# A change to a kernel

A Trainium2 kernel in raw Bass. Each change is traced through the code before it is run; then its result is given, and at the end why.

## The inputs

From the reference program:

~~~python
kernel_name = 'mk_flamingo_gated_d2_seqx_r4_5ebe53'
~~~

The reference program's inputs, by name, type and shape:

~~~text
x: float32 [4, 512, 512]
itok_BxS_13_99985: int32 [4, 512]
ctx_2048: float32 [4, 512, 512]
g_xattn: float32 [2]
g_ffn: float32 [2]
L0_ffn_SU_ug: float32 [512]
L0_ffn_SU_dp: float32 [2048]
L0_ffn_Wscale_ug: float32 [4096]
L0_ffn_Wscale_dp: float32 [512]
L0_ffn_W_up: float32 [2048, 512]
L0_ffn_W_gate: float32 [2048, 512]
L0_ffn_W_down: float32 [512, 2048]
L1_xattn_w: float32 [512]
L1_xattn_u: float32 [512]
L1_ffn_gate_w: float32 [512, 8]
L1_ffn_w1: float32 [8, 512, 448]
L1_ffn_w2: float32 [8, 448, 512]
L1_ffn_w3: float32 [8, 512, 448]
L1_ffn_sw1: float32 [512, 448]
L1_ffn_sw2: float32 [448, 512]
L1_ffn_sw3: float32 [512, 448]
L1_ffn_expert_bias: float32 [8]
~~~

## The kernel

This version passes the check below. Parts that the changes do not touch are left out, as marked.

~~~python
import concourse.bass as bass
from concourse import mybir
from contextlib import ExitStack
ALU = mybir.AluOpType
ACT = mybir.ActivationFunctionType
AX = mybir.AxisListType
F32 = mybir.dt.float32
F32R = mybir.dt.float32r
I32 = mybir.dt.int32
P = 128
D = 512
DC = D // P
TOK = 2048
TT = TOK // P
EPS = 1e-5
E0 = 4
VOCAB = 25000
# ... lines 18 to 21 left out
NJ = F0 // FB
NB = 4
# ... lines 24 to 26 left out
NU = NB * DC
BIG = 34.0
LOWEST = -1.0e38
KEY_T, VALUE_T, BACK_T = (0, 2, 4, 6), (1, 3, 5, 7), (3, 5, 6, 8)
E1 = 8
HID = 448
HC = 4
HF = HID // P
HR = HID - HF * P
# ... lines 36 to 41 stand in the diff
    ("up", 5), ("router", 8), ("up", 6), ("router", 9), ("up", 7), ("router", 10), ("up", 8), ("router", 11),
    ("up", 9), ("up", 10), ("router", 12), ("router", 13), ("router", 14), ("router", 15)] + [("up", t) for t in range(11, TT)]
NTURN = len(TURNS)
MORE = NTURN - TT
# ... lines 46 to 52 stand in the diff
            wkv_w, wkv_u, gate_w, w1, w2, w3, sw1, sw2, sw3, expert_bias, consts, out):
    es = ExitStack()
    with es:
        def sem(name):
            return es.enter_context(nc.semaphore(name))
        bank = [es.enter_context(nc.psum_tensor(f"bank{i}", [P, 512], F32)) for i in range(8)]
        xs1_dram = nc.dram_tensor("xs1_sorted", (NT1 * P, D), F32).ap()
        y1_dram = nc.dram_tensor("y1_all", ((TT + NT1) * P, D), F32).ap()
# ... lines 61 to 64 left out
        def keep(name, shape, dt=F32):
            t = nc.alloc_sbuf_tensor_at(name, shape, dt, offset=top[0])
            size = 4
            for n in shape[1:]:
                size *= n
            top[0] += (size + 31) // 32 * 32
            return t
        cst = keep("cst", [P, C_W])
        gates = keep("gates", [P, 4])
        zero = keep("zero", [P, P])
        reset = keep("reset", [P, E1, TT])
        slot = keep("slot", [P, TT], I32)
        gates_raw = keep("gates_raw", [P, 4])
        tab = keep("tab", [P, T_ROWS])
        wrow = keep("wrow", [P, D])
        stats = keep("stats", [P, TT, 6])
        mv = keep("mv", [P, TT, 2])
        vare = keep("vare", [P, TT])
        rstd = keep("rstd", [P, TT])
        xres = keep("xres", [P, TT, D])
        negm = keep("negm", [P, TT])
        nmr = keep("nmr", [P, TT])
# ... lines 87 to 93 stand in the diff
        def place(name, shape, at, dt=F32):
            return nc.alloc_sbuf_tensor_at(name, shape, dt, offset=ground + at)
        def run(at, *parts):
            made = []
            for part in parts:
                made.append(place(part[0], part[1], at, part[2] if len(part) > 2 else F32))
                size = 4
                for n in part[1][1:]:
                    size *= n
                at += (size + 31) // 32 * 32
            return made
        KB = 1024
        RING, DOWN, WD16, WN, X_A, X_B, HIDDEN, XNB, WKV = (
            0, 32 * KB, 48 * KB, 80 * KB, 94464, 94464 + 16 * KB, 94464 + 32 * KB, 94464 + 44 * KB, 94464 + 46 * KB)
        W_AT = 3840
        xs0, xs1, xh0, xh1, xl0, xl1, sg0, sg1, mid0, mid1, hh0, hh1, hl0, hl1, ysb0, ysb1 = run(
            RING, ("xs0", [P, D]), ("xs1", [P, D]), ("xh0", [P, DC, P], F32R), ("xh1", [P, DC, P], F32R),
# ... lines 111 to 115 left out
        tab_in = place("tab_in", [T_ROWS, P], RING + 30 * KB)
        nat = place("nat", [P, 2, DC, D], DOWN)
        nat_late = place("nat_late", [P, 2, DC, D], WD16 + 16 * KB)
        nat_at = [nat[:, 0, :, :], nat[:, 1, :, :], nat_late[:, 0, :, :], nat_late[:, 1, :, :]]
        xg = place("xg", [P, 4, D], WD16)
        lane = place("lane", [P, TT, P], WD16 + 8 * KB, F32R)
        mark = place("mark", [P, TT, 2, NT0], RING, F32R)
        seen = place("seen", [P, TT, NT0], RING + 4 * KB)
        wh = place("wh", [P, E0 * DC, D], X_A, F32R)
        wl = place("wl", [P, E0 * DC, D], X_A + 32 * KB, F32R)
        wdn, tok_raw, tok_sb, ge, mask = run(
# ... lines 127 to 141 left out
        xd = [place(f"xd{i}", [P, DC, 512], (X_A, X_B)[i]) for i in range(2)]
        bs0, bs1, bhh0, bhh1, bhl0, bhl1 = run(
# ... lines 144 to 146 left out
        xnb = place("xnb", [P, 4, P], XNB)
        yg = [place(f"yg{i}", [P, D], WKV + 2 * KB * i) for i in range(4)]
        xnf = place("xnf", [P, 4, D], WKV + 8 * KB)
        xnc, vT, ce0, ce1, cev, cnum, cd, co, cp, cq = run(
# ... lines 151 to 153 left out
        cy_b = place("cy_b", [P, 512], RING)
        W = place("W", [P, 2, 2, W_W], W_AT, F32R)
        Wh, Wl = W[:, :, 0, :], W[:, :, 1, :]
        wst0, xsd0, xsd1, dxh0, dxl0, dxh1, dxl1, dxr0, dxr1, row4, row5, dsg, dmid0, dmid1, dhh0, dhh1, dhl0, dhl1, dys0, dys1 = run(
# ... lines 158 to 163 left out
        dmid, dhh, dhl, dys = (dmid0, dmid1), (dhh0, dhh1), (dhl0, dhl1), (dys0, dys1)
        wst1, wst2, row, sel1, mask1, upto1, before1, base1, nt1, tend1, tst1, tex1, tex1_i, tend1_i, slf, slw, slr, rsc = run(
            WKV, ("wst1", [P, 2048]), ("wst2", [P, 2048]), ("row", [P, 4, D]), ("sel1", [P, TT, E1]), ("mask1", [P, E1, TT]),
            ("upto1", [P, E1, TT]), ("before1", [P, E1, TT]), ("base1", [P, E1 * TT + E1]), ("nt1", [P, E1]), ("tend1", [P, E1]), ("tst1", [P, E1]), ("tex1", [P, 48]),
            ("tex1_i", [P, 48], I32), ("tend1_i", [P, E1], I32), ("slf", [P, 2, TT]), ("slw", [P, 2, TT], I32),
            ("slr", [P, 2, TT], I32), ("rsc", [P, 2, TT]))
        rows_at = [row[:, i, :] for i in range(4)] + [row4[:, :], row5[:, :]] + [place(f"row{6 + i}", [P, D], X_A + (20 + 2 * i) * KB)[:, :] for i in range(2)]
        wst = (wst0, wst1, wst2)
        prob, pb, best, bix, bixf, tmp8, sel0, red = run(
            RING, ("prob", [P, TT, E1]), ("pb", [P, TT, E1]), ("best", [P, TT, 8]), ("bix", [P, TT, 8], mybir.dt.uint32),
            ("bixf", [P, TT, 8]), ("tmp8", [P, TT, E1]), ("sel0", [P, TT, E1]), ("red", [P, TT]))
# ... lines 175 to 181 stand in the diff
        s_cst = sem("s_cst")
        s_ch = sem("s_ch")
        s_gl = sem("s_gl")
        s_x = [sem(f"s_xin{i}") for i in range(4)]
        s_ctx = [sem(f"s_ctx{i}") for i in range(E0)]
# ... lines 187 to 214 left out
        s_yg = [sem(f"s_yg{i}") for i in range(4)]
        s_x1 = sem("s_x1")
        s_out = sem("s_out")
# ... lines 218 to 258 left out
        s_cna = sem("s_cna")
# ... lines 260 to 280 left out
        s_dy = sem("s_dy")
        s_dst = [sem(f"s_dst{i}") for i in range(2)]
# ... lines 283 to 292 left out
        s_rank1 = sem("s_rank1")
        s_slot1 = sem("s_slot1")
        s_row = sem("s_row")
        s_rsc = [sem(f"s_rsc{i}") for i in range(8)]
        s_dxr = sem("s_dxr")
        s_shl = sem("s_shl")
        s_sha = sem("s_sha")
        s_x4 = sem("s_x4")
        x_v = x.rearrange("b (i p) d -> p (b i) d", p=P)
        out_v = out.rearrange("b (i p) d -> p (b i) d", p=P)
# ... lines 303 to 309 left out
        def wait(eng, s, v):
            if not isinstance(v, int) or v > 0:
                eng.wait_ge(s, v)
# ... lines 313 to 335 left out
        def _(sp):
            sp.dma_start(cst[:, 0:C_H], consts[:, 0:C_H]).then_inc(s_cst, 16)
# ... lines 338 to 344 left out
            sp.dma_start(cst[:, C_H:C_W], consts[:, C_H:C_W]).then_inc(s_ch, 16)
            for i in range(4):
                sp.wait_ge(s_xg[i], 16)
            for q in range(4):
                sp.dma_start(xres[:, 4 * q:4 * q + 4, :], x_v[:, 4 * q:4 * q + 4, :]).then_inc(s_x[q], 16)
# ... lines 350 to 394 left out
            sp.dma_start(bias8[:, :], expert_bias.rearrange("(a n) -> a n", a=1).broadcast_to([P, E1])).then_inc(s_b8, 16)
# ... lines 396 to 399 left out
            def store(t):
                sp.wait_ge(s_dy, t + 1)
                sp.dma_start(y1_dram[t * P:(t + 1) * P, :], dys[t % 2][:, :]).then_inc(s_dst[t % 2], 16)
            for t in range(TT - 2):
                store(t)
            for i in range(8):
                sp.wait_ge(s_rsc[i], 16 * 2 * TT // 8)
# ... lines 407 to 412 left out
            for i in range(2):
                sp.wait_ge(s_dst[i], 16 * TT // 2)
            sp.wait_ge(s_zeroed, 16 * 5)
            for t in range(TT + 2, TT + NT1 - 2):
                if t % 2 == 0 and t <= TT + 2 * TT:
                    wait(sp, s_sha, (t - TT - 2) // 2)
                    sp.dma_start(row[:, 0, :], y1_dram[(t - TT - 2) // 2 * P:((t - TT - 2) // 2 + 1) * P, :]).then_inc(s_shl, 16)
                load(t + 2)
# ... lines 421 to 430 stand in the diff
            pool.memset(zero[:, :], 0.0).then_inc(s_zero, 1)
            def inv_std(n, q):
                pool.wait_ge(s_var, NT0 + n + 1)
                pool.tensor_tensor(rstd[:, 4 * q:4 * q + 4], vare[:, 4 * q:4 * q + 4],
                                   cst[:, C_HALF:C_HALF + 4], ALU.pow).then_inc(s_rstd, 1)
            def offset(n, q):
                pool.wait_ge(s_rstd, NT0 + n + 1)
                pool.tensor_tensor(nmr[:, 4 * q:4 * q + 4], negm[:, 4 * q:4 * q + 4], rstd[:, 4 * q:4 * q + 4], ALU.mult).then_inc(s_nmr, 1)
            def gather(t):
                wait(pool, s_xn, t - 3)
                pool.indirect_dma_start(xg[:, t % 4, :], None, x_rows,
                                        bass.IndirectOffsetOnAxis(ap=from_i[:, t:t + 1], axis=0)).then_inc(s_xg[t % 4], 16)
# ... lines 443 to 445 left out
            for t in range(NT0):
                pool.wait_ge(s_var, t + 1)
                pool.tensor_tensor(rs0[:, t % 4:t % 4 + 1], va0[:, t % 4:t % 4 + 1], cst[:, C_HALF:C_HALF + 1], ALU.pow).then_inc(s_rstd, 1)
# ... lines 449 to 452 left out
            for q in range(NB):
                for i in range(4 * q, 4 * q + 4):
# ... lines 455 to 458 left out
                    pool.indirect_dma_start(yg[i % 4][:, :], None, y_dram,
                                            bass.IndirectOffsetOnAxis(ap=slot[:, i:i + 1], axis=0))\
                        .then_inc(s_yg[i % 4], 16)
# ... lines 462 to 473 left out
            def w_raw(idx, p):
                pool.dma_start(w_rows(p, (HID, HID, D)[p]), w_part(idx, p)).then_inc(s_wst[p], 16)
# ... lines 476 to 478 left out
            def w_high(idx, p, slot):
                pool.dma_start(w_place(Wh, slot, p, (HID, HID, D)[p]), w_part(idx, p)).then_inc(s_whi[p], 16)
            def w_low(idx, p, slot):
                width = (HID, HID, D)[p]
                pool.wait_ge(s_wst[p], 16 * idx)
                pool.wait_ge(s_whi[p], 16 * (idx + 1))
                pool.tensor_tensor(w_place(Wl, slot, p, width), w_rows(p, width), f32(w_place(Wh, slot, p, width)), ALU.subtract)\
                    .then_inc((s_w13, s_w13, s_w2)[p], 1)
                if p < 2:
                    pool.wait_ge(s_w13, 2 * idx + p + 1)
                else:
                    pool.wait_ge(s_w2, idx + 1)
# ... lines 491 to 498 left out
            def shared_low(p):
                if p == 0:
                    pool.wait_ge(s_wsh, 32)
                    pool.wait_ge(s_gwhi, 16)
                    pool.tensor_tensor(w_place(Wl, 1, 0, G_W)[:, :, HID:G_W], w_rows(0, G_W)[:, :, HID:G_W],
                                       f32(w_place(Wh, 1, 0, G_W))[:, :, HID:G_W], ALU.subtract).then_inc(s_gwlow, 1)
# ... lines 505 to 508 left out
                pool.tensor_tensor(w_place(Wl, 1, p, width), w_rows(p, width, 0), f32(w_place(Wh, 1, p, width)), ALU.subtract)\
# ... lines 510 to 514 left out
            def w_cut(idx, p, slot):
                width = (HID, HID, D)[p]
                pool.wait_ge(s_wst[p], 16 * idx)
                alone(idx)
                pool.tensor_copy(w_place(Wh, slot, p, width), w_rows(p, width)).then_inc(s_wcut, 1)
            def w_low_of(idx, p, slot):
                width = (HID, HID, D)[p]
                pool.wait_ge(s_wcut, 3 * idx - 2 + p)
                pool.tensor_tensor(w_place(Wl, slot, p, width), w_rows(p, width), f32(w_place(Wh, slot, p, width)), ALU.subtract)\
                    .then_inc((s_w13, s_w13, s_w2)[p], 1)
                if p < 2:
# ... lines 526 to 546 stand in the diff
                else:
                    pool.wait_ge(s_cn, n)
                c = n % DC
                pool.dma_start(vT[:, :], ctx_v[:, n // DC, c, :]).then_inc(s_vn, 16)
            def limit(n):
                pool.wait_ge(s_cf, n + 1)
                wait(pool, s_cd, n - 1)
                pool.tensor_scalar(ce[n % 2][:, 2, :], cd[:, :], wlim[:, n % DC:n % DC + 1], None, ALU.min).then_inc(s_cm, 1)
            def numerator(n):
                pool.wait_ge(s_cn, n + 1)
                pool.tensor_tensor(cnum[:, :], cnum[:, :], cp[:, 0:512], ALU.add).then_inc(s_cna, 1)
            def quotient(n):
                pool.wait_ge(s_cna, n + 1)
                pool.wait_ge(s_cd, n + 1)
                wait(pool, s_cr, n)
                pool.tensor_tensor(c_out(n)[:, :], cnum[:, :], ce[n % 2][:, 2, :], ALU.mult).then_inc(s_cy, 1)
            pool.wait_ge(s_zero, 1)
            values(0)
            for b in range(1, NB):
# ... lines 566 to 571 left out
                for c in range(DC):
# ... lines 573 to 577 left out
                    if b == 1 and c < 3:
                        pool.dma_start(xs1_dram.rearrange("(q p r) (a d) -> q p (r a) d", p=P, q=3, d=P)[c],
                                       zero[:, :].unsqueeze(1).broadcast_to([P, NT1 // 3 * DC, P])).then_inc(s_zeroed, 16)
                    if b == 2 and c < 2:
                        pool.dma_start(y1_dram[(TT + E1 - 1) * P:, :].rearrange("(q p r) (a d) -> q p (r a) d", p=P, q=2, d=P)[c],
                                       zero[:, :].unsqueeze(1).broadcast_to([P, TT * DC, P])).then_inc(s_zeroed, 16)
# ... lines 584 to 591 left out
            pool.memset(pace[:, :], 0.0).then_inc(s_zero, 1)
# ... lines 593 to 616 left out
            pool.wait_ge(s_co, NU)
            for p in range(1, 3):
                w_raw(1, p)
# ... lines 620 to 624 left out
            for p in range(3):
                w_raw(2, p)
            pool.wait_ge(s_slot1, 1)
            for t in range(TT):
                for k in range(2):
                    n = 2 * t + k
                    pool.wait_ge(s_row, n + 1)
# ... lines 632 to 661 stand in the diff
            act.dma_start(gates_raw[:, 0:2], g_xattn.rearrange("(a n) -> a n", a=1).broadcast_to([P, 2])).then_inc(s_gl, 16)
            act.dma_start(gates_raw[:, 2:4], g_ffn.rearrange("(a n) -> a n", a=1).broadcast_to([P, 2])).then_inc(s_gl, 16)
            act.wait_ge(s_gl, 32)
            act.activation(gates[:, :], gates_raw[:, :], ACT.Tanh).then_inc(s_gate, 1)
            for j in range(E0 * DC):
                act.wait_ge(s_ctx[j // DC], 16)
                act.activation(wh[:, j, :], nat_at[j // DC][:, j % DC, :], ACT.Copy).then_inc(s_wh, 1)
            act.dma_start(wrow[:, :], wscale_dp.rearrange("(a n) -> a n", a=1).broadcast_to([P, D])).then_inc(s_wrow, 16)
            def x_high(t):
                act.wait_ge(s_xT, t + 1)
                wait(act, s_up, t - 1)
                act.activation(xh[t % 2][:, :, :].rearrange("p k n -> p (k n)"), bank[0][:, :], ACT.Copy).then_inc(s_xh, 1)
            x_high(0)
            for t in range(NT0 + 2):
# ... lines 676 to 681 left out
                if 1 <= t <= NT0:
                    act.wait_ge(s_mT, t)
                    wait(act, s_down, t - 2)
                    act.activation(hh[(t - 1) % 2][:, :, :].rearrange("p k n -> p (k n)"), bank[1][:, :], ACT.Copy).then_inc(s_hh, 1)
                if t >= 2:
                    act.wait_ge(s_down, t - 1)
                    wait(act, s_yst[t % 2], 16 * (t // 2 - 1))
                    act.activation(ysb[t % 2][:, :], bank[4 + t % 2][:, :], ACT.Copy).then_inc(s_y, 1)
                if t == 3:
                    act.wait_ge(s_tabT, 2)
                    act.activation(tab[:, :], bank[6][:, 0:T_ROWS], ACT.Copy).then_inc(s_tabc, 1)
                    act.wait_ge(s_tabc, 1)
                    act.mul(tab[:, T_SUG:T_SDP], tab[:, T_SUG:T_SDP], float(D) ** -0.5).then_inc(s_tabc, 1)
                    act.mul(tab[:, T_SDP:T_WUP], tab[:, T_SDP:T_WUP], float(F0) ** -0.5).then_inc(s_tabc, 1)
                    act.wait_ge(s_wrow, 16)
                    act.mul(wrow[:, :], wrow[:, :], gates[:, 2:3]).then_inc(s_tabc, 1)
            def turn_high(b, c, bk):
                act.wait_ge(s_bT, DC * b + c + 1)
                act.mul(xq[b % 2][:, c, :], bank[bk][:, :], tab[:, T_SUG + c:T_SUG + c + 1]).then_inc(s_bTh, 1)
            def mixed_high(b, c, bk):
                act.wait_ge(s_bq, 2 * b + 2)
                act.wait_ge(s_hx, DC * b + c + 1)
                act.activation(xTh[b % 2][:, c, :], bank[bk][:, :], ACT.Copy).then_inc(s_hxh, 1)
            def gu_high(j, m):
                for i in range(2):
                    act.wait_ge(s_wn[m], 16 * (j + 1))
                    wait(act, s_kept[j % 2], 16 * 3 * (j // 2))
                    act.activation(G[:, j % 2, i, 0, m, :, :], wn[m][:, DC * i:DC * i + DC, :], ACT.Copy).then_inc(s_ghi, 1)
            def down_high(j):
                for f in range(2):
                    act.wait_ge(s_wdt, 2 * j + f + 1)
                    wait(act, s_kept[j % 2], 16 * 3 * (j // 2))
                    act.activation(DN[:, j % 2, f, 0, :], wdt[:, f, :], ACT.Copy).then_inc(s_wdh, 1)
# ... lines 715 to 719 left out
            def hidden_high(g):
                act.wait_ge(s_bh, g + 1)
                wait(act, s_bd, g - 1)
                act.activation(bhh[g % 2][:, :], bs[g % 2][:, :], ACT.Copy).then_inc(s_bhh, 1)
# ... lines 724 to 728 left out
            def c_norm(n):
# ... lines 730 to 732 left out
                for i in range(4):
                    t = 4 * b + i
                    last = act.activation(xnc[:, i, :], xres[:, t, c * P:(c + 1) * P], ACT.Identity,
                                          bias=nmr[:, t:t + 1], scale=rstd[:, t:t + 1])
                last.then_inc(s_cxn, 1)
# ... lines 738 to 744 left out
            def w16(n):
                act.wait_ge(s_w16, n + 1)
                act.activation(wd16[:, :, 32 * n:32 * n + 32],
                               bank[6 + n % 2][:, :].rearrange("p (n c) -> p c n", c=FC), ACT.Copy).then_inc(s_w16c, 1)
# ... lines 749 to 765 left out
            for g in range(NG):
# ... lines 767 to 786 left out
                else:
# ... lines 788 to 797 left out
                    if step_at(k, 2) is not None:
                        spread(DC * (b - 1) + step_at(k, 2))
                    if step_at(k, 4) is not None and step_at(k, 4) < DC - 1:
# ... lines 801 to 805 left out
            def d_x(q, par, ups):
                act.wait_ge(s_dxT, q + 1)
                wait(act, s_dup, ups)
                act.activation(dxh[par][:, :, :].rearrange("p k n -> p (k n)"), bank[0][:, :], ACT.Copy).then_inc(s_dxh, 1)
# ... lines 810 to 814 left out
            def d_x_router(t):
# ... lines 816 to 818 left out
                act.activation(dxr[t % 2][:, :, :].rearrange("p k n -> p (k n)"), bank[0][:, :], ACT.Copy).then_inc(s_dxr, 1)
# ... lines 820 to 823 left out
                act.activation(dsg[:, :], bank[2][:, 0:HID], ACT.Silu).then_inc(s_dsg, 1)
            def d_hid(t):
                act.wait_ge(s_dmT, t + 1)
                wait(act, s_dd, t - 1)
                act.activation(dhh[t % 2][:, :, :].rearrange("p k n -> p (k n)"), bank[1][:, :], ACT.Copy).then_inc(s_dhh, 1)
# ... lines 829 to 835 stand in the diff
                    xn(turn_of("router", HELD + 4))
                if t + 1 < TT:
                    d_x_shared(t + 1)
                if t == 0:
                    c_norm(NU - DC)
                if t in VALUE_T[1:]:
                    exps(NU - DC + VALUE_T.index(t))
                d_gate(t)
                if t == VALUE_T[0]:
                    exps(NU - DC)
                if t in KEY_T:
                    spread(NU - DC + KEY_T.index(t))
# ... lines 848 to 859 left out
                if t in VALUE_T[:-1]:
                    c_norm(NU - DC + VALUE_T.index(t) + 1)
# ... lines 862 to 883 left out
        def _(pe):
# ... lines 885 to 892 left out
            pe.matmul(bank[5][:, n:n + E0], ones, upto[:, :, TT - 1], start=True, stop=True).then_inc(s_rank, 1)
# ... lines 894 to 950 left out
            def prep_w(j, f, bk):
                pe.matmul(bank[bk][:, :], cst[:, C_H:C_H + P], wd16[:, 2 * j + f, :], start=True, stop=True).then_inc(s_pw, 1)
# ... lines 953 to 958 left out
            def mix(b, c, bk):
                pe.wait_ge(s_bq, 2 * b + 1 + c // 2)
                pe.matmul(bank[bk][:, :], cst[:, C_H:C_H + P], xq[b % 2][:, c, :], start=True, stop=True).then_inc(s_hx, 1)
# ... lines 962 to 1102 left out
            def d_up(t, par, shared):
                slot = 1
                if not shared:
                    e = pe.value_load(tex1_i[0:1, bass.ds(t - TT, 1)], min_val=0, max_val=E1 - 1)
                    pe.wait_ge(s_wcut, e * 3 + 2)
                    slot = e % 2
# ... lines 1109 to 1138 left out
            def d_down(t, par, shared):
                slot = 1
                if not shared:
                    e = pe.value_load(tex1_i[0:1, bass.ds(t - TT, 1)], min_val=0, max_val=E1 - 1)
                    pe.wait_ge(s_wcut, e * 3 + 3)
                    slot = e % 2
# ... lines 1145 to 1147 left out
                wait(pe, s_dy, t)
# ... lines 1149 to 1163 left out
            for t in range(TT):
# ... lines 1165 to 1169 left out
                if t in KEY_T:
                    s = NU - DC + KEY_T.index(t)
                    pe.wait_ge(s_cf, s)
                    c_keys(s)
                if t in BACK_T:
                    s = NU - DC + BACK_T.index(t)
# ... lines 1176 to 1181 left out
                if t >= 1:
                    d_mid(t - 1, (t - 1) % 2)
                if t == LATE + 1:
                    w = E1 * TT
                    pe.wait_ge(s_mask1, 1)
# ... lines 1187 to 1193 stand in the diff
                    d_router(HELD + 4)
                    d_x_shared("router", HELD + 6)
                    d_router(HELD + 5)
                    d_x_shared("router", HELD + 7)
                    d_router(HELD + 6)
# ... lines 1199 to 1201 left out
                if HELD - 4 <= t < HELD:
                    if t in BACK_T:
                        pe.wait_ge(s_co, NU - DC + BACK_T.index(t) + 1)
# ... lines 1205 to 1215 left out
            with pe.Fori(TT + 2, TT + NT1 - 2, 2) as t:
# ... lines 1217 to 1221 left out
            T = TT + NT1 - 1
# ... lines 1223 to 1229 left out
        def _(dve):
            rt = [0]
            def chain(ins):
                rt[0] += 1
                ins.then_inc(s_rt, 1)
                dve.wait_ge(s_rt, rt[0])
# ... lines 1236 to 1240 left out
            for e in range(E0 + 1):
                last = dve.tensor_scalar(ge[:, e, :], bank[4][:, 0:TT], float(e * (VOCAB // E0)) if 0 < e < E0 else (-3.0e9 if e == 0 else 3.0e9),
                                         None, ALU.is_ge)
            chain(last)
            dve.tensor_tensor(mask[:, :, :], ge[:, 0:E0, :], ge[:, 1:E0 + 1, :], ALU.subtract).then_inc(s_gate, 1)
# ... lines 1246 to 1250 left out
            dve.tensor_tensor(ge[:, 0:E0, :], upto[:, :, :], mask[:, :, :], ALU.subtract).then_inc(s_rt, 1)
# ... lines 1252 to 1276 left out
            for c in range(4):
                lanes = [P, 4, P]
                dve.tensor_tensor(lane[:, 4 * c:4 * c + 4, :], cst[:, C_IOTA:C_IOTA + P].unsqueeze(1).broadcast_to(lanes),
                                  lane_f[:, 4 * c:4 * c + 4].unsqueeze(2).broadcast_to(lanes), ALU.is_equal).then_inc(s_lane, 1)
            def w_low(j):
                dve.wait_ge(s_wh, j + 1)
                dve.tensor_tensor(wl[:, j, :], nat_at[j // DC][:, j % DC, :], f32(wh[:, j, :]), ALU.subtract).then_inc(s_wl, 1)
# ... lines 1284 to 1294 left out
            def deviations(q, signed=False):
                for i in range(4 * q, 4 * q + 4):
                    last = dve.bn_aggr(mv[:, i, :], stats[:, i, :])
# ... lines 1298 to 1300 left out
                dve.tensor_scalar(vare[:, 4 * q:4 * q + 4], mv[:, 4 * q:4 * q + 4, 1], EPS, None, ALU.add).then_inc(s_var, 1)
            def statistics(q, signed=False):
                for i in range(4 * q, 4 * q + 4):
                    last = dve.bn_stats(stats[:, i, :], xres[:, i, :])
                chain(last)
                deviations(q, signed)
            def x_stats(t):
# ... lines 1308 to 1310 left out
                dve.tensor_scalar(va0[:, t % 4:t % 4 + 1], mv0[:, t % 4, 1:2], EPS, None, ALU.add).then_inc(s_var, 1)
            def x_norm(t):
                dve.wait_ge(s_rstd, t + 1)
                wait(dve, s_xT, t - 1)
                dve.tensor_scalar(xs[t % 2][:, :], xg[:, t % 4, :], mv0[:, t % 4, 0:1], rs0[:, t % 4:t % 4 + 1],
                                  ALU.subtract, ALU.mult).then_inc(s_xn, 1)
            def x_low(t):
                dve.wait_ge(s_xh, t + 1)
                dve.tensor_tensor(xl[t % 2][:, :, :].rearrange("p k n -> p (k n)"), bank[0][:, :],
                                  f32(xh[t % 2][:, :, :]).rearrange("p k n -> p (k n)"), ALU.subtract).then_inc(s_xl, 1)
# ... lines 1321 to 1334 left out
            for t in range(NT0 + 1):
# ... lines 1336 to 1339 left out
                if t < NT0:
                    dve.wait_ge(s_sg, t + 1)
                    wait(dve, s_mT, t - 1)
                    dve.tensor_tensor(mid[t % 2][:, :], bank[2 + t % 2][:, :], sg[t % 2][:, :], ALU.mult).then_inc(s_mid, 1)
                if t + 3 < NT0:
                    x_stats(t + 3)
                if t >= 1:
                    dve.wait_ge(s_hh, t)
                    dve.tensor_tensor(hl[(t - 1) % 2][:, :, :].rearrange("p k n -> p (k n)"), bank[1][:, :],
                                      f32(hh[(t - 1) % 2][:, :, :]).rearrange("p k n -> p (k n)"), ALU.subtract).then_inc(s_hl, 1)
            def residual(q):
                dve.wait_ge(s_x[q], 16)
                for i in range(4 * q, 4 * q + 4):
                    dve.wait_ge(s_yg[i % 4], 16 * (i // 4 + 1))
                    dve.scalar_tensor_tensor(out=xres[:, i, :], in0=yg[i % 4][:, :], scalar=gates[:, 0:1], in1=xres[:, i, :],
                                             op0=ALU.mult, op1=ALU.add).then_inc(s_x1, 1)
                    dve.wait_ge(s_x1, i + 1)
                    last = dve.bn_stats(stats[:, i, :], xres[:, i, :])
                chain(last)
                deviations(q)
            def normal(b, c):
# ... lines 1361 to 1363 left out
                for i in range(4):
                    t = 4 * b + i
                    dve.tensor_scalar(xnb[:, i, :], xres[:, t, c * P:(c + 1) * P], mv[:, t, 0:1], rstd[:, t:t + 1],
                                      ALU.subtract, ALU.mult).then_inc(s_xnb, 1)
# ... lines 1368 to 1372 left out
            def full_mix(b):
                t, s = xq[b % 2], xd[b % 2]
                dve.tensor_tensor(t[:, 0:2, :], s[:, 0:2, :], s[:, 2:4, :], ALU.add).then_inc(s_bq, 1)
                dve.tensor_tensor(t[:, 2:4, :], s[:, 0:2, :], s[:, 2:4, :], ALU.subtract).then_inc(s_bq, 1)
            def mixed_low(b, c, bk):
                dve.wait_ge(s_hxh, DC * b + c + 1)
                dve.tensor_tensor(xTl[b % 2][:, c, :], bank[bk][:, :], f32(xTh[b % 2][:, c, :]), ALU.subtract).then_inc(s_hxl, 1)
            def gu_low(j, m):
                for i in range(2):
                    dve.wait_ge(s_ghi, 4 * j + 2 * m + i + 1)
                    dve.tensor_tensor(G[:, j % 2, i, 1, m, :, :], wn[m][:, DC * i:DC * i + DC, :],
                                      f32(G[:, j % 2, i, 0, m, :, :]), ALU.subtract).then_inc(s_glo, 1)
            def down_scale(j, f, bk):
                dve.wait_ge(s_pw, 2 * j + f + 1)
                wait(dve, s_wdl, 2 * j)
                dve.scalar_tensor_tensor(out=wdt[:, f, :], in0=bank[bk][:, :], scalar=tab[:, T_SDP + 2 * j + f:T_SDP + 2 * j + f + 1],
                                         in1=wrow[:, :], op0=ALU.mult, op1=ALU.mult).then_inc(s_wdt, 1)
            def down_low(j):
                for f in range(2):
                    dve.wait_ge(s_wdh, 2 * j + f + 1)
                    dve.tensor_tensor(DN[:, j % 2, f, 1, :], wdt[:, f, :], f32(DN[:, j % 2, f, 0, :]), ALU.subtract).then_inc(s_wdl, 1)
            def hidden(g):
                dve.wait_ge(s_gu, g + 1)
                dve.wait_ge(s_bs, g + 1)
                dve.scalar_tensor_tensor(out=bs[g % 2][:, :], in0=bank[1][:, :], scalar=tab[:, T_WUP + g % NK:T_WUP + g % NK + 1],
                                         in1=bs[g % 2][:, :], op0=ALU.mult, op1=ALU.mult).then_inc(s_bh, 1)
            def hidden_low(g):
                dve.wait_ge(s_bhh, g + 1)
                dve.tensor_tensor(bhl[g % 2][:, :], bs[g % 2][:, :], f32(bhh[g % 2][:, :]), ALU.subtract).then_inc(s_bhl, 1)
            def add_batch(b):
                for i in range(4):
# ... lines 1404 to 1407 left out
                    dve.tensor_tensor(xres[:, 4 * b + i, :], bank[2 + i][:, :], xres[:, 4 * b + i, :], ALU.add).then_inc(s_acc, 1)
            def norm(out_ap, in_ap, t, scale):
                return dve.tensor_scalar(out_ap, in_ap, mv[:, t, 0:1], scale, ALU.subtract, ALU.mult)
            def front(n):
# ... lines 1412 to 1416 left out
                dve.scalar_tensor_tensor(out=cd[:, :], in0=bank[6][:, :], scalar=decay, in1=co[:, 0:512],
                                         op0=ALU.subtract, op1=ALU.subtract).then_inc(s_cf, 1)
            def sums(n):
# ... lines 1420 to 1422 left out
                wait(dve, s_cr, n if n <= NU - DC + 1 else n - 1)
                chain(dve.tensor_tensor(cev[:, :], vT[:, :], e[:, 1, :], ALU.mult))
                wait(dve, s_cna, n)
# ... lines 1426 to 1428 left out
                dve.tensor_tensor(cnum[:, :], vT[:, :], e[:, 2, :], ALU.mult).then_inc(s_cn, 1)
# ... lines 1430 to 1433 left out
            def add_out(n, bk):
# ... lines 1435 to 1437 left out
                dve.scalar_tensor_tensor(out=x_part, in0=bank[bk][:, :].rearrange("p (i c) -> p i c", i=4), scalar=gates[:, 1:2],
                                         in1=x_part, op0=ALU.mult, op1=ALU.add).then_inc(s_co, 1)
# ... lines 1440 to 1444 left out
            for i in range(4):
                norm(xnf[:, i, :], xres[:, i, :], i, rstd[:, i:i + 1]).then_inc(s_xnb, 1)
# ... lines 1447 to 1454 left out
            for g in range(NG):
# ... lines 1456 to 1458 left out
                more = b == 0 and j + 1 < NJ
# ... lines 1460 to 1509 left out
            def d_x(t):
                dve.wait_ge(s_dxh, t + 1)
                dve.tensor_tensor(dxl[t % 2][:, :, :].rearrange("p k n -> p (k n)"), bank[0][:, :],
                                  f32(dxh[t % 2][:, :, :]).rearrange("p k n -> p (k n)"), ALU.subtract).then_inc(s_dxl, 1)
            def d_mul(t):
# ... lines 1515 to 1520 left out
                dve.tensor_tensor(dmid[t % 2][:, full:].rearrange("p (a n) -> p a n", n=HR),
                                  bank[3][:, full:HID].unsqueeze(1).broadcast_to([P, 2, HR]),
                                  dsg[:, full:].unsqueeze(1).broadcast_to([P, 2, HR]), ALU.mult).then_inc(s_dmid, 1)
            def d_hid(t):
# ... lines 1525 to 1527 left out
                dve.tensor_tensor(dhh[t % 2][HR:P, HF, :], bank[1][HR:P, HF * P:HC * P],
                                  f32(dhh[t % 2][HR:P, HF, :]), ALU.subtract).then_inc(s_dhl, 1)
            def per_token(ap):
                return ap.unsqueeze(2).broadcast_to([P, TT, E1])
            def scores():
                dve.wait_ge(s_lp, TT - HELD)
                dve.tensor_copy(lg[:, HELD + 4:TT, :].rearrange("p i e -> p (i e)"), bank[5][:, 4 * E1:(TT - HELD) * E1]).then_inc(s_lr, 1)
# ... lines 1535 to 1538 left out
                dve.tensor_tensor(lg[:, :, :], lg[:, :, :], per_token(red[:, :]), ALU.subtract).then_inc(s_lg, 1)
                dve.wait_ge(s_ex8, 1)
                chain(dve.tensor_reduce(red[:, :], prob[:, :, :], AX.X, ALU.add))
                chain(dve.reciprocal(red[:, :], red[:, :]))
                chain(dve.tensor_tensor(prob[:, :, :], prob[:, :, :], per_token(red[:, :]), ALU.mult))
                chain(dve.tensor_tensor(pb[:, :, :], prob[:, :, :], bias8[:, :].unsqueeze(1).broadcast_to([P, TT, E1]), ALU.add))
                for t in range(TT):
                    last = dve.max(best[:, t, :], pb[:, t, :])
                chain(last)
            def choice():
                for t in range(TT):
                    last = dve.max_index(bix[:, t, :], best[:, t, :], pb[:, t, :])
                chain(last)
                chain(dve.tensor_copy(bixf[:, :, :], bix[:, :, :]))
                count = cst[:, C_IOTA:C_IOTA + E1].unsqueeze(1).broadcast_to([P, TT, E1])
                for k in range(2):
                    last = dve.tensor_tensor(sel[k][:, :, :], per_token(bixf[:, :, k]), count, ALU.is_equal)
                chain(last)
                dve.tensor_tensor(mask1[:, :, :].rearrange("p e i -> p i e"), sel[0][:, :, :], sel[1][:, :, :], ALU.add).then_inc(s_mask1, 1)
                dve.wait_ge(s_mask1, 1)
                chain(dve.tensor_tensor_scan(upto1[:, :, :].rearrange(flat), reset[:, :, :].rearrange(flat), mask1[:, :, :].rearrange(flat),
                                             0.0, ALU.mult, ALU.add))
                dve.tensor_tensor(before1[:, :, :], upto1[:, :, :], mask1[:, :, :], ALU.subtract).then_inc(s_mask1, 1)
                for k in range(2):
                    chain(dve.tensor_tensor(tmp8[:, :, :], sel[k][:, :, :], prob[:, :, :], ALU.mult))
                    chain(dve.tensor_reduce(rsc[:, k, :], tmp8[:, :, :], AX.X, ALU.add))
                    chain(dve.tensor_tensor(rsc[:, k, :], rsc[:, k, :], rstd[:, :], ALU.mult))
            def places():
                dve.wait_ge(s_rank1, 1)
                n = E1 * TT
                chain(dve.tensor_copy(base1[:, :], bank[5][:, 0:n + E1]))
                rank = base1[:, 0:n].rearrange("p (e i) -> p i e", i=TT)
                chain(dve.tensor_tensor(cmp1[:, :, :], base1[:, n:n + E1].unsqueeze(2).broadcast_to([P, E1, TT]),
# ... lines 1572 to 1580 stand in the diff
                    chain(dve.tensor_reduce(slf[:, k, :], tmp8[:, :, :], AX.X, ALU.add))
                dve.tensor_copy(slw[:, :, :], slf[:, :, :]).then_inc(s_slot1, 1)
            def results():
                chain(dve.tensor_scalar(slf[:, :, :], slf[:, :, :], float(TOK), None, ALU.add))
# ... lines 1585 to 1590 stand in the diff
                dve.tensor_copy(tex1_i[:, :], tex1[:, :]).then_inc(s_slot1, 1)
            rows_done = [0]
            def rows(count):
                for n in range(rows_done[0], min(2 * TT, rows_done[0] + count)):
                    t, k = divmod(n, 2)
                    wait(dve, s_rsc[n % 8], 16 * (n // 8))
                    norm(rows_at[n % 8], xres[:, t, :], t, rsc[:, k, t:t + 1]).then_inc(s_row, 1)
# ... lines 1598 to 1602 left out
            for t in range(TT):
                if HELD - 4 < t <= HELD:
                    r = t + 3
                    dve.wait_ge(s_lp, r - HELD + 1)
                    dve.tensor_copy(lg[:, r, :], bank[5][:, (r - HELD) * E1:(r - HELD + 1) * E1]).then_inc(s_lr, 1)
                if t + 1 < TT:
                    d_x(t + 1)
                if t in VALUE_T[2:]:
                    sums(NU - DC + VALUE_T.index(t))
# ... lines 1612 to 1617 left out
                if t in KEY_T:
                    front(NU - DC + KEY_T.index(t))
                if t in BACK_T:
                    add_out(NU - DC + BACK_T.index(t), 5)
                if t in VALUE_T[:2]:
                    sums(NU - DC + VALUE_T.index(t))
                if t == LATE - 1:
                    dve.wait_ge(s_co, NU)
# ... lines 1626 to 1628 left out
                if t - 1 in VALUE_T[:2]:
                    invert(NU - DC + VALUE_T.index(t - 1))
                if t in VALUE_T[2:]:
                    invert(NU - DC + VALUE_T.index(t))
# ... lines 1633 to 1648 left out
            for t in range(TT + 2, TT + NT1):
                if t + 1 < TT + NT1:
                    d_x(t + 1)
                d_mul(t)
                d_hid(t - 1)
# ... lines 1654 to 1673 stand in the diff
    return a.reshape(NJ, 2, P, DC, P).transpose(0, 4, 1, 3, 2)
def packed_down(a):
    import numpy as np
    k, p = np.arange(HC)[None, :], np.arange(P)[:, None]
    return a[..., np.where(k < HF, k * P + p, HF * P + p % HR), :]
LAYOUTS = {'ctx_2048': turned_context, 'L0_ffn_W_gate': turned_weights, 'L0_ffn_W_up': turned_weights,
           'L1_ffn_w2': packed_down, 'L1_ffn_sw2': packed_down}
def shape_constants():
    import numpy as np
    def had(n):
        h = np.ones((1, 1), np.float32)
# ... lines 1685 to 1688 left out
    c[:, C_ID:C_ID + P] = np.eye(P)
    c[:, C_TRI:C_TRI + P] = np.triu(np.ones((P, P)), 1)
    c[:, C_ONES:C_ONES + P] = 1.0
    c[:, C_H:C_H + P] = had(P)
    c[:, C_H16:C_H16 + P] = np.kron(np.eye(8), had(16))
# ... lines 1694 to 1699 stand in the diff
        'L0_ffn_SU_ug', 'L0_ffn_SU_dp', 'L0_ffn_Wscale_ug', 'L0_ffn_Wscale_dp', 'L0_ffn_W_up', 'L0_ffn_W_gate', 'L0_ffn_W_down',
        'L1_xattn_w', 'L1_xattn_u', 'L1_ffn_gate_w', 'L1_ffn_w1', 'L1_ffn_w2', 'L1_ffn_w3',
        'L1_ffn_sw1', 'L1_ffn_sw2', 'L1_ffn_sw3', 'L1_ffn_expert_bias']
def kernel(**inputs):
    import numpy as _np
# ... lines 1705 to 1722 left out
~~~

## The check

Each version is built for the chip and then run in the instruction-level simulator with its race detector on. The run must end, and the outputs must be finite and agree with the reference within bounds. A version can fail by a data race, a semaphore race, a deadlock, NaN or inf, wrong values, a read of memory that it has not written, or a refusal by the build. The simulator fills memory that was never written with NaN and refuses most reads of bytes that still belong to an earlier tile.

## Change 1, to the kernel above

~~~diff
--- before.py
+++ after.py
@@ -36,6 +36,7 @@
 HELD = 8
 LATE = 9
 NT1 = 2 * TT + E1 - 1
+FIRST, SWAP = 2, E1 - 2
 G_W = HID + E1
 W_1, W_3, W_2, W_W = 0, HC * G_W, HC * (G_W + HID), HC * (G_W + HID + D)
 TURNS = [("up", t) for t in range(5)] + [
@@ -46,7 +47,8 @@
 C_ID, C_TRI, C_ONES, C_THR, C_IOTA = 0, 128, 256, 384, 400
 C_HALF = C_IOTA + P
 C_LANE = C_HALF + 4
-C_H = C_LANE + 4
+C_EX = C_LANE + 4
+C_H = C_EX + E1
 C_H16 = C_H + P
 C_W = C_H + 2 * P
 def program(nc, x, tok, ctx, g_xattn, g_ffn, su_ug, su_dp, wscale_ug, wscale_dp, w_up, w_gate, w_down,
@@ -87,7 +89,7 @@
         rtr = keep("rtr", [P, DC, E1])
         lg = keep("lg", [P, TT, E1])
         bias8 = keep("bias8", [P, E1])
-        pace = keep("pace", [P, 32])
+        pace = keep("pace", [P, 64])
         wlim = keep("wlim", [P, DC])
         wub = keep("wub", [P, DC])
         ground = top[0]
@@ -175,7 +177,13 @@
         sel = (sel0, sel1)
         cmp1 = place("cmp1", [P, E1, TT], RING + 512)
         tcmp1 = place("tcmp1", [P, 48, E1 - 1], RING + 1024)
-        fin_low, fin_high = run(W_AT, ("fin_low", [P, TT, D]), ("fin_high", [P, 8, D]))
+        bigm, big8, bigx, isl, swp, order_f, order_i, move, need_f, need_i = run(
+            RING, ("bigm", [P, E1]), ("big8", [P, E1]), ("bigx", [P, E1], mybir.dt.uint32), ("isl", [P, E1]), ("swp", [P, E1]),
+            ("order_f", [P, E1]), ("order_i", [P, E1], I32), ("move", [P, 4]), ("need_f", [P, TT]), ("need_i", [P, TT], I32))
+        reach = place("reach", [P, E1, TT], RING + 512)
+        reach_i = place("reach_i", [P, E1, TT], RING + 2560, I32)
+        has = place("has", [P, E1, TT], RING + 3072)
+        fetched = [rows_at[2 + i] for i in range(6)]
         ident = cst[:, C_ID:C_ID + P]
         tri = cst[:, C_TRI:C_TRI + P]
         ones = cst[:, C_ONES:C_ONES + P]
@@ -421,10 +429,7 @@
                 store(t - 2)
             for t in range(TT + NT1 - 4, TT + NT1):
                 store(t)
-            for t in range(0, TT, 2):
-                sp.wait_ge(s_x4, t + 2)
-                sp.dma_start(out_v[:, t:t + 2, :], xres[:, t:t + 2, :]).then_inc(s_out, 16)
-            sp.wait_ge(s_out, 16 * TT // 2)
+            sp.wait_ge(s_out, 16 * TT)
         @block.gpsimd
         def _(pool):
             pool.wait_ge(s_cst, 16)
@@ -526,21 +531,21 @@
                     pool.wait_ge(s_w13, 2 * idx + p + 1)
                 else:
                     pool.wait_ge(s_w2, idx + 1)
-            def w_all(idx, slot, ups, downs, more=True):
+            def w_all(idx, slot, ups, downs, nxt=None):
                 pool.wait_ge(s_dup, ups)
                 for p in range(2):
                     w_cut(idx, p, slot)
                 for p in range(2):
                     w_low_of(idx, p, slot)
-                    if more:
+                    if nxt is not None:
                         alone(idx)
-                        w_raw(idx + 1, p)
+                        w_raw(nxt, p)
                 pool.wait_ge(s_dd, downs)
                 w_cut(idx, 2, slot)
                 w_low_of(idx, 2, slot)
-                if more:
+                if nxt is not None:
                     alone(idx)
-                    w_raw(idx + 1, 2)
+                    w_raw(nxt, 2)
             def values(n):
                 if n == 0:
                     pool.wait_ge(s_x1, TT)
@@ -632,30 +637,40 @@
                     pool.indirect_dma_start(xs1_dram, bass.IndirectOffsetOnAxis(ap=slw[:, k, t:t + 1], axis=0),
                                             rows_at[n % 8], None).then_inc(s_rsc[n % 8], 16)
             pool.wait_ge(s_slot1, 2)
-            w_all(2, 1, TT, TT)
+            def expert_at(place):
+                return pool.value_load(order_i[0:1, bass.ds(place, 1)], min_val=0, max_val=E1 - 1) + 1
+            w_all(2, 1, TT, TT, expert_at(2))
             def w_next(idx, slot, more=True):
                 last = pool.value_load(tend1_i[0:1, bass.ds(idx - 3, 1)], min_val=1, max_val=NT1)
-                w_all(idx, slot, last + TT, last + TT, more)
+                w_all(idx, slot, last + TT, last + TT, expert_at(idx) if more else None)
             with pool.Fori(3, E1 - 2, 2) as idx:
                 w_next(idx, 0)
                 w_next(idx + 1, 1)
             w_next(E1 - 1, 0)
             w_next(E1, 1, False)
-            last = pool.value_load(tend1_i[0:1, E1 - 2:E1 - 1], min_val=1, max_val=NT1 - 1)
-            half = (last + TT + 1) // 2
-            for i in range(2):
-                pool.wait_ge(s_dst[i], half * 16)
+            def add_results(t):
+                for f in (2 * t, 2 * t + 1):
+                    pool.wait_ge(s_rsc[2 + f % 6], 16 * (2 * TT // 8 + f // 6 + 1))
+                low, high = fetched[2 * t % 6], fetched[(2 * t + 1) % 6]
+                pool.tensor_tensor(low, low, high, ALU.add).then_inc(s_cna, 1)
+                pool.wait_ge(s_cna, NU + t + 1)
+                pool.wait_ge(s_sha, t + 1)
+                pool.tensor_tensor(xres[:, t, :], xres[:, t, :], low, ALU.add).then_inc(s_x4, 1)
+                pool.wait_ge(s_x4, t + 1)
+                pool.dma_start(out_v[:, t, :], xres[:, t, :]).then_inc(s_out, 16)
+            for t in range(TT):
+                n = pool.value_load(need_i[0:1, t:t + 1], min_val=1, max_val=NT1)
+                pool.wait_ge(s_dst[0], (n + TT + 1) // 2 * 16)
+                pool.wait_ge(s_dst[1], (n + TT) // 2 * 16)
                 alone(None)
-            for t in range(TT):
-                pool.indirect_dma_start(fin_low[:, t, :], None, y1_dram,
-                                        bass.IndirectOffsetOnAxis(ap=slr[:, 0, t:t + 1], axis=0)).then_inc(s_yg[t % 4], 16)
-            for i in range(2):
-                pool.wait_ge(s_dst[i], 16 * ((TT + NT1 + 1 - i) // 2))
-            for t in range(TT):
-                if t >= 8:
-                    pool.wait_ge(s_x4, t - 7)
-                pool.indirect_dma_start(fin_high[:, t % 8, :], None, y1_dram,
-                                        bass.IndirectOffsetOnAxis(ap=slr[:, 1, t:t + 1], axis=0)).then_inc(s_rsc[t % 8], 16)
+                wait(pool, s_x4, t - 2)
+                for k in range(2):
+                    f = 2 * t + k
+                    pool.indirect_dma_start(fetched[f % 6], None, y1_dram,
+                                            bass.IndirectOffsetOnAxis(ap=slr[:, k, t:t + 1], axis=0)).then_inc(s_rsc[2 + f % 6], 16)
+                if t >= 1:
+                    add_results(t - 1)
+            add_results(TT - 1)
         @block.scalar
         def _(act):
             act.dma_start(tok_raw[:, :], tok_v).then_inc(s_tok, 16)
@@ -829,7 +844,7 @@
             def d_y(t):
                 act.wait_ge(s_dd, t + 1)
                 wait(act, s_dst[t % 2], 16 * (t // 2))
-                act.activation(dys[t % 2][:, :], bank[4][:, :], ACT.Copy).then_inc(s_dy, 1)
+                act.mul(dys[t % 2][:, :], bank[4][:, :], gates[:, 3:4]).then_inc(s_dy, 1)
             d_x_shared(0)
             for t in range(TT):
                 if t == LATE:
@@ -1187,7 +1202,9 @@
                     pe.matmul(bank[5][:, 0:w], tri, mask1[:, :, :].rearrange("p e i -> p (e i)"), start=True, stop=False)
                     pe.wait_ge(s_mask1, 2)
                     pe.matmul(bank[5][:, 0:w], ones, before1[:, :, :].rearrange("p e i -> p (e i)"), start=False, stop=True)
-                    pe.matmul(bank[5][:, w:w + E1], ones, upto1[:, :, TT - 1], start=True, stop=True).then_inc(s_rank1, 1)
+                    pe.matmul(bank[5][:, w:w + E1], ones, upto1[:, :, TT - 1], start=True, stop=True)
+                    pe.matmul(bank[5][:, w + E1:2 * w + E1], ones, upto1[:, :, :].rearrange("p e i -> p (e i)"),
+                              start=True, stop=True).then_inc(s_rank1, 1)
                 if HELD - 4 <= t < HELD:
                     d_x_shared("router", t + 4)
                 if t == LATE:
@@ -1572,9 +1589,25 @@
                                         cst[:, C_THR:C_THR + TT].unsqueeze(1).broadcast_to([P, E1, TT]), ALU.is_gt))
                 chain(dve.tensor_reduce(nt1[:, :], cmp1[:, :, :], AX.X, ALU.add))
                 chain(dve.tensor_scalar(nt1[:, :], nt1[:, :], 1.0, None, ALU.max))
+                iota = cst[:, C_IOTA:C_IOTA + E1]
+                chain(dve.tensor_tensor(bigm[:, :], nt1[:, :], cst[:, C_EX:C_EX + E1], ALU.add))
+                chain(dve.max(big8[:, :], bigm[:, :]))
+                chain(dve.max_index(bigx[:, :], big8[:, :], bigm[:, :]))
+                dve.tensor_tensor(move[:, 1:2], big8[:, 0:1], nt1[:, SWAP:SWAP + 1], ALU.subtract)
+                chain(dve.tensor_copy(move[:, 0:1], bigx[:, 0:1]))
+                chain(dve.tensor_scalar(isl[:, :], iota, move[:, 0:1], None, ALU.is_equal))
+                chain(dve.scalar_tensor_tensor(out=swp[:, :], in0=iota, scalar=float(SWAP), in1=isl[:, :],
+                                               op0=ALU.is_equal, op1=ALU.subtract))
+                chain(dve.scalar_tensor_tensor(out=nt1[:, :], in0=swp[:, :], scalar=move[:, 1:2], in1=nt1[:, :],
+                                               op0=ALU.mult, op1=ALU.add))
                 chain(dve.tensor_tensor_scan(tend1[:, :], ones[:, 0:E1], nt1[:, :], 0.0, ALU.mult, ALU.add))
                 chain(dve.tensor_tensor(tst1[:, :], tend1[:, :], nt1[:, :], ALU.subtract))
                 chain(dve.tensor_scalar(tst1[:, :], tst1[:, :], float(P), None, ALU.mult))
+                chain(dve.tensor_tensor(bigm[:, :], swp[:, :], tst1[:, :], ALU.mult))
+                chain(dve.tensor_reduce(move[:, 2:3], bigm[:, :], AX.X, ALU.add))
+                chain(dve.tensor_scalar(move[:, 2:3], move[:, 2:3], -1.0, None, ALU.mult))
+                chain(dve.scalar_tensor_tensor(out=tst1[:, :], in0=swp[:, :], scalar=move[:, 2:3], in1=tst1[:, :],
+                                               op0=ALU.mult, op1=ALU.add))
                 chain(dve.tensor_tensor(rank, rank, tst1[:, :].unsqueeze(1).broadcast_to([P, TT, E1]), ALU.add))
                 for k in range(2):
                     chain(dve.tensor_tensor(tmp8[:, :, :], rank, sel[k][:, :, :], ALU.mult))
@@ -1585,6 +1618,21 @@
                 chain(dve.tensor_tensor(slr[:, 0, :], slf[:, 0, :], slf[:, 1, :], ALU.min))
                 chain(dve.tensor_tensor(slr[:, 1, :], slf[:, 0, :], slf[:, 1, :], ALU.max))
                 chain(dve.tensor_copy(tend1_i[:, :], tend1[:, :]))
+                chain(dve.tensor_scalar(move[:, 0:1], move[:, 0:1], float(-SWAP), None, ALU.add))
+                chain(dve.scalar_tensor_tensor(out=order_f[:, :], in0=swp[:, :], scalar=move[:, 0:1], in1=cst[:, C_IOTA:C_IOTA + E1],
+                                               op0=ALU.mult, op1=ALU.add))
+                chain(dve.tensor_copy(order_i[:, :], order_f[:, :]))
+                n = E1 * TT
+                far = bank[5][:, n + E1:2 * n + E1].rearrange("p (e i) -> p e i", i=TT)
+                chain(dve.tensor_scalar(reach_i[:, :, :], far, float(P - 1), None, ALU.add))
+                chain(dve.tensor_scalar(reach_i[:, :, :], reach_i[:, :, :], 7, None, ALU.logical_shift_right))
+                chain(dve.tensor_scalar(has[:, :, :], far, 0.0, None, ALU.is_gt))
+                chain(dve.tensor_copy(reach[:, :, :], reach_i[:, :, :]))
+                chain(dve.scalar_tensor_tensor(out=reach[:, :, :], in0=tst1[:, :].unsqueeze(2).broadcast_to([P, E1, TT]), scalar=1.0 / P,
+                                               in1=reach[:, :, :], op0=ALU.mult, op1=ALU.add))
+                chain(dve.tensor_tensor(reach[:, :, :], reach[:, :, :], has[:, :, :], ALU.mult))
+                chain(dve.tensor_reduce(need_f[:, :], reach[:, :, :].rearrange("p e i -> p i e"), AX.X, ALU.max))
+                chain(dve.tensor_copy(need_i[:, :], need_f[:, :]))
                 chain(dve.tensor_tensor(tcmp1[:, :, :], cst[:, C_IOTA:C_IOTA + 48].unsqueeze(2).broadcast_to([P, 48, E1 - 1]),
                                         tend1[:, 0:E1 - 1].unsqueeze(1).broadcast_to([P, 48, E1 - 1]), ALU.is_ge))
                 chain(dve.tensor_reduce(tex1[:, :], tcmp1[:, :, :], AX.X, ALU.add))
@@ -1654,20 +1702,8 @@
                 if t % 2 == 1 and t <= TT + 2 * TT + 1:
                     i = (t - TT - 3) // 2
                     dve.wait_ge(s_shl, 16 * (i + 1))
-                    dve.scalar_tensor_tensor(out=xres[:, i, :], in0=row[:, 0, :], scalar=gates[:, 3:4], in1=xres[:, i, :],
-                                             op0=ALU.mult, op1=ALU.add).then_inc(s_sha, 1)
+                    dve.tensor_tensor(xres[:, i, :], row[:, 0, :], xres[:, i, :], ALU.add).then_inc(s_sha, 1)
             d_hid(TT + NT1 - 1)
-            dve.wait_ge(s_sha, TT)
-            for i in range(4):
-                dve.wait_ge(s_yg[i], 2 * 16 * TT // 4)
-            for t in range(TT):
-                last = dve.scalar_tensor_tensor(out=xres[:, t, :], in0=fin_low[:, t, :], scalar=gates[:, 3:4],
-                                                in1=xres[:, t, :], op0=ALU.mult, op1=ALU.add)
-            chain(last)
-            for t in range(TT):
-                dve.wait_ge(s_rsc[t % 8], 16 * (2 * TT // 8 + t // 8 + 1))
-                dve.scalar_tensor_tensor(out=xres[:, t, :], in0=fin_high[:, t % 8, :], scalar=gates[:, 3:4],
-                                         in1=xres[:, t, :], op0=ALU.mult, op1=ALU.add).then_inc(s_x4, 1)
 def turned_context(a):
     return a.transpose(0, 2, 1)
 def turned_weights(a):
@@ -1694,6 +1730,7 @@
     c[:, C_THR:C_THR + 16] = P * np.arange(16)
     c[:, C_IOTA:C_IOTA + P] = np.arange(P)
     c[:, C_LANE] = np.arange(P)
+    c[:, C_EX:C_EX + E1] = [0.0 if FIRST <= e <= SWAP else -64.0 for e in range(E1)]
     c[:, C_HALF:C_HALF + 4] = -0.5
     return c
 _INS = ['x', 'itok_BxS_13_99985', 'ctx_2048', 'g_xattn', 'g_ffn',
~~~

### Trace

1. Hunks in diff order.
- Constants `FIRST, SWAP = 2, 6`. `C_EX` adds 8 columns to `cst`.
- `pace` goes from 32 to 64 columns.
- `fin_low`/`fin_high` go. Small tensors are placed at `RING`, with `reach`, `reach_i`, `has` and `fetched` (`rows_at[2..7]`).
- SP: the final stores go, and it waits `s_out` for `16 * TT`.
- Pool: `w_all` takes `nxt`, read from `order_i`. A new tail uses `need_i`, `s_dst`, `s_rsc[2..7]`, `s_cna`, `s_sha`, `s_x4` and `s_out`.
- ACT: `d_y` multiplies by `gates[:, 3:4]`.
- PE: a fourth matmul writes `bank[5]` columns 136 to 263.
- DVE: swap arithmetic in `places`, and order and need in `results`. The final adds go.
- The host fills `C_EX`.

2. Space. `cst` grows by 32 bytes and `pace` by 128, so `ground` moves by 160. The known `keep` tensors come to about 41 KB. WKV starts at 141568, and its last printed run takes 24576+2048+544+96+384+32+512 = 28192. The sum is roughly 210.8 KB against about 212,800 bytes. `T_ROWS` and another WKV run are left out, so an exact total cannot be formed, but the growth is 160 bytes.

3. RING layout in bytes. `bigm` 0, `big8` 32, `bigx` 64, `isl` 96, `swp` 128, `order_f` 160, `order_i` 192, `move` 224, `need_f` 256, `need_i` 320 to 384. `reach` 512 to 1024, `tcmp1` 1024 to 2368, `reach_i` 2560 to 3072, `has` 3072 to 3584. W starts at 3840, so Pool's late reads of `order_i` and `need_i` are not overwritten by weights. The old run has `prob` 0 to 512, `pb` to 1024, `tmp8` 2560 to 3072 and `sel0` 3072 to 3584. `prob` is last read in `choice()`, before the swap writes. `tmp8` and `sel0` are last read in `places()`, before `results()` writes `reach_i` and `has`. `cy_b` at RING is finished by `dve.wait_ge(s_co, NU)` at LATE-1.

4. Swap arithmetic. `C_EX` is 0 for experts 2 to 6 and -64 elsewhere; tile counts are at most 16, so the top is among 2 to 6. Take L=3, nt[3]=7, nt[6]=4. `move[:,1]` = 3, and `swp` is +1 at 6 and -1 at 3. Then nt becomes 7 at place 6 and 4 at place 3. The scan gives starts by place. `move[:,2]` = start6 - start3, negated. Index 6 receives start3 and index 3 receives start6, which is each expert's own start. With L=6 `swp` is zero. Does the unchained write of `move[:, 1:2]` lack an order? The next chained copy is later on the same strictly FIFO engine, and its semaphore is waited before `move` is read. `bigx` column 0 is the first match, and the copy converts uint32 to fp32.

5. Order. `order_f` = iota + swp*(L-6): place 6 holds L and place L holds 6. Weights 1 and 2 are preloaded, for places 0 and 1, which are never swapped. `w_all(2, ..., expert_at(2))` fetches place 2. Fori gives idx 3 and 5, each with its successor: `w_next(3)` fetches place 3, `w_next(6)` place 6, `w_next(7)` place 7, and `w_next(8)` fetches none. PE's `tex1_i` counts place ends, and the slot is `e % 2` by place. That agrees. `order_i` is chained before the `s_slot1` increment Pool waits for with `s_slot1, 2`. `w_part` is left out; it already took a runtime index.

6. Fourth matmul. w=128, so the columns end at 264 of 512. `upto1` is complete under `pe.wait_ge(s_mask1, 2)`. Its `start` clears written bits for the bank, but no later matmul of the rank groups accumulates, and the data stays. `s_rank1` now sits on the last matmul, and matmuls complete in order. Could bank 5 be rewritten before `results()` reads `far`? The printed feed-forward reads use banks 0 to 4; the router logits and `add_out` in bank 5 precede this. Some PE lines are left out, and nothing printed writes it later.

7. Need. `far` is the number of tokens of an expert in tiles 0 to i, summed over partitions. (far+127)>>7 is the count of tiles reached: 1 gives 1, 128 gives 1, 129 gives 2. The int32 logical shift is exact in raw-bit mode, by the Trainium skill's DVE scalar-operand page. Adding tst/128 gives an end in tiles, and `has` zeroes empty experts. The max is at least 1, because every token has two experts. Ranks order by tile and then by partition (`before1` plus `tri`), so this bounds every row that tile t gathers.

8. Store waits. For n=1 with TT=16, parity 0 needs 18//2 = 9 stores (tiles 0 to 16) and parity 1 needs 17//2 = 8. For n=39 it is 28 and 27, exactly the stores of 55 tiles. Can two stores share a semaphore in flight? `d_y` waits `s_dst[t % 2], 16 * (t // 2)` before refilling the buffer, so only one is in flight per parity.

9. Unwritten rows. The zero fill starts at tile TT+7. If a gather is judged on the whole `y1_dram`, the first seven expert tiles must be stored. The old wait on `tend1_i[E1-2]` gave that. Now need[0] does it when some token of tile 0 reaches the expert at place 7: its start is at least 7, so need is at least 8. With 128 tokens choosing two of eight this is likely, unless `bias8` holds them off that expert. If judged by actual rows, it holds regardless.

10. Fetch ring. f=0 uses index 0 and semaphore 2, and waits 16*5; scatters left 16*4. f=6 waits 16*6, and f=31 (index 1) waits 16*10. Gather t=3 overwrites the slots of t=0 after `s_x4` reaches 1; t=15 needs 13, which is add 12. The add increments `s_cna` to NU+1 onward, and numerators leave it at NU=16. Scatters finished earlier: SP waits all of `s_rsc` before loading expert rows, whose stores Pool awaits. Do rows 6 and 7 alias anything live? They lie at X_A+20 KB to 24 KB, where `dxr` appears to fall by size, and the router is finished. Row 0, used by the shared load, is excluded by `rows_at[2 + i]`.

11. xres. DVE adds shared tile i at t=19+2i, up to t=49 for i=15, and increments `s_sha`. Pool adds after `s_sha, t + 1`, then waits `s_x4` and stores. Sixteen stores give 256 on `s_out`, as SP waits. DVE, PE and SP wait for nothing from this tail, and all weights are loaded before it, so no cycle forms. Scaling in `d_y` covers shared and expert rows once each; the removed DVE multiplies match. `gates` was written by ACT at the very start, and DVE uses and ACT waits follow long before `d_y`.

12. `alone(None)` now runs sixteen times instead of twice, and `pace` is wider. The body is left out. A counter inside it could matter, and it cannot be judged.

13. Weighing. No printed line fails. The riskiest new access is Pool's gather of `y1_dram` while later stores run, closed by the `s_dst` waits from `need_i`, and the ring reuse, closed by `wait(pool, s_x4, t - 2)`. Remaining risk lies in `alone` and in unseen users of bank 5. A pass is forecast.

Verdict before the run: it passes the check (chance of passing: 79 in 100).

### Result

The version failed with a semaphore race.

~~~text
SemaphoreRace: The program ends on core 0 but no engine of the core is ordered after these semaphore increments. Wait for each on core 0 before the program ends (a plain Pool drain also waits for Pool's own DMAs):
  semaphore $227 s_dst0: SP (I-749) (incremented it to 448)
  semaphore $228 s_dst1: SP (I-747) (incremented it to 432)
~~~

## Trying a fix

The message names SP's last stores: `s_dst0` reaches 448 = 16 * 28 at tile 54, and `s_dst1` reaches 432 = 16 * 27 at tile 53, out of tiles 0 to 54. Earlier stores are followed by `d_y`, which waits before refilling `dys[t % 2]`; the last of each parity has no such successor. Change 1 removed Pool's wait for `16 * ((TT + NT1 + 1 - i) // 2)`. Its replacement follows `need_i`, which stops at the last tile that a token uses and may stop short of the fixed count 39: a need of 37 waits only for 27 and 26 stores. SP then waits for `s_out` alone. As the message asks, this repair waits for 28 and 27 stores. At the end of SP, which issued them, it keeps Pool's early gathers.

~~~diff
--- before.py
+++ after.py
@@ -430,4 +430,6 @@
             for t in range(TT + NT1 - 4, TT + NT1):
                 store(t)
+            for i in range(2):
+                sp.wait_ge(s_dst[i], 16 * ((TT + NT1 + 1 - i) // 2))
             sp.wait_ge(s_out, 16 * TT)
         @block.gpsimd
~~~

The two waits ask for 448 and 432, exactly the values in the message, and SP reaches them after issuing every store, so they can be met and close no cycle. Pool's waits by `need_i` stay. The printed uses of `s_out`, `s_x4`, `s_cna`, `s_sha` and `s_rsc` all have final waits. What remains is a fault hidden behind the end-of-program report, such as wrong values or the unprinted body of `alone`. Chance of passing: 86 in 100.

The patched version passed the check.

The run confirms that the two SP waits end the race report and that no other fault stood behind it in the simulator; the patched version was not run on a chip. The patch cures the fault: SP now stays until the last store of each parity has landed. Pool's early gathers and its waits by `need_i` are kept, so no part of the change is given up.

## Why change 1 failed

The rule comes from the message: when the program ends, some engine must be ordered after each DMA's semaphore increment, as here after those of SP's last stores. Before the change Pool's wait for the fixed totals gave this whatever the data. Both totals were left uncovered, so the largest `n` was likely 37 or less, if the checker counts waits on loaded values; no printed output shows `n`.

On a chip the unawaited stores fill rows of `y1_dram` that no gather reads, so this run's output is likely unharmed. The Trainium skill's DMA page wants a DMA semaphore at 0 at first use; what a late increment does to a following run was not tried.

The trace in hindsight. The gap opens at step 8. Its figures are true, but it computed "For n=39 it is 28 and 27, exactly the stores of 55 tiles" and stopped there, as if the largest legal value were the value met. 4096 assignments are 32 full tiles, and 7 more come only from rounding each expert up to whole tiles, at least one each, which takes 896 unused rows over the eight experts. At n = 38 the last increment of `s_dst0` is unawaited; at any smaller `n` the last increments of both are.

Step 1 dropped the removed `s_dst` wait from its list, and step 11 checked the end of the program only for `s_out`. Step 11 also said that "DVE, PE and SP wait for nothing from this tail", which is false for SP: its `sp.wait_ge(s_out, 16 * TT)` waits for Pool's output stores. That wait is SP's last line, so the conclusion that no cycle forms still stands. Setting the removed totals against every remaining `s_dst` wait would have shown the gap: SP's stop at 128, ACT's reach 432 for `s_dst0` and 416 for `s_dst1`, and Pool's depend on data.

Step 13's "No printed line fails" is false, and so is its account of the remaining risk, which leaves out the last stores: it weighed the `need_i` waits for the gathers alone. They do order the gathers after the rows they read, but they do not cover the program's end.

To carry over. When a change removes a wait for the full total of a semaphore that DMAs raise, or replaces it by waits on a runtime value, compute the final total of the semaphore and check that, for every runtime value and not just the maximum, some engine of the core is ordered after the last increment before the program ends.
